# A change to a kernel

A Trainium2 kernel in raw Bass. Each change is traced through the code before it is run; then its result is given, and at the end why.

## The inputs

The reference program's inputs, by name, type and shape:

~~~text
x: float32 [2, 256, 128]
ctx_1024: float32 [2, 512, 128]
mask_BxSxS2_bk1: bool [2, 256, 512]
L0_attn_ln1_g: float32 [128]
L0_attn_ln1_b: float32 [128]
L0_attn_ln_g: float32 [128]
L0_attn_ln_b: float32 [128]
L0_attn_w1_w: float32 [128, 128]
L0_attn_w1_b: float32 [128]
L0_attn_v1_w: float32 [128, 128]
L0_attn_v1_b: float32 [128]
L0_attn_w2_w: float32 [128, 128]
L0_attn_w2_b: float32 [128]
L0_attn_conv_w: float32 [128, 1, 3]
L0_attn_dt_w: float32 [128, 128]
L0_attn_dt_b: float32 [128]
L0_attn_Bp_w: float32 [128, 16]
L0_attn_Bp_b: float32 [16]
L0_attn_Cp_w: float32 [128, 16]
L0_attn_Cp_b: float32 [16]
L0_attn_A_log: float32 [128, 16]
L0_attn_D_p: float32 [128]
L0_attn_ln2_g: float32 [128]
L0_attn_ln2_b: float32 [128]
L0_attn_ff1_w: float32 [128, 384]
L0_attn_ff1_b: float32 [384]
L0_attn_ff2_w: float32 [384, 128]
L0_attn_ff2_b: float32 [128]
L0_xattn_cos: float32 [512, 32]
L0_xattn_sin: float32 [512, 32]
L0_xattn_ln_lat_g: float32 [128]
L0_xattn_ln_lat_b: float32 [128]
L0_xattn_ln_ctx_g: float32 [128]
L0_xattn_ln_ctx_b: float32 [128]
L0_xattn_Wq: float32 [128, 1024]
L0_xattn_Wkv: float32 [128, 2048]
L0_xattn_Wo: float32 [1024, 128]
L0_xattn_bo: float32 [128]
L0_ffn_router_w: float32 [8, 128]
L0_ffn_expert_w1: float32 [8, 512, 128]
L0_ffn_expert_w2: float32 [8, 128, 512]
L1_attn_Wd_q_w: float32 [128, 64]
L1_attn_Wd_q_b: float32 [64]
L1_attn_Wu_q_w: float32 [64, 128]
L1_attn_Wu_q_b: float32 [128]
L1_attn_Wq_r_w: float32 [64, 128]
L1_attn_Wq_r_b: float32 [128]
L1_attn_Wk_r_w: float32 [128, 128]
L1_attn_Wk_r_b: float32 [128]
L1_attn_Wd_kv_w: float32 [128, 64]
L1_attn_Wd_kv_b: float32 [64]
L1_attn_Wu_k_w: float32 [64, 128]
L1_attn_Wu_k_b: float32 [128]
L1_attn_Wu_v_w: float32 [64, 128]
L1_attn_Wu_v_b: float32 [128]
L1_attn_Wo_w: float32 [128, 128]
L1_attn_Wo_b: float32 [128]
L1_xattn_Wq: float32 [128, 16, 8]
L1_xattn_bq: float32 [16, 8]
L1_xattn_Wk: float32 [128, 16, 8]
L1_xattn_bk: float32 [16, 8]
L1_xattn_Wv: float32 [128, 16, 8]
L1_xattn_bv: float32 [16, 8]
L1_xattn_Wo: float32 [16, 8, 128]
L1_xattn_bo: float32 [128]
L1_ffn_gate_w: float32 [32, 128]
L1_ffn_e_bias: float32 [32]
L1_ffn_up_w: float32 [32, 64, 128]
L1_ffn_down_w: float32 [32, 128, 64]
L1_ffn_shared_up_w: float32 [256, 128]
L1_ffn_shared_down_w: float32 [128, 256]
~~~

## The kernel

This version passes the check below. Parts that the changes do not touch are left out, as marked.

~~~python
from contextlib import ExitStack
import numpy as np
from concourse import mybir
P = 128
D = 128
B, T = 2, 256
N = B * T
NJ = N // P
CS = 512
NC_TILES = B * CS // P
STATE = 16
GD = P // STATE
# ... lines 13 to 44 left out
def program(nc, a, out):
# ... lines 46 to 48 left out
    with ctx:
# ... lines 50 to 113 left out
        rstd = sb("rstd", [P, len(NORMS), NC_TILES])
        vareps = sb("vareps", [P, NC_TILES])
        neghalf = sb("neghalf", [P, NC_TILES])
        xT = sb("xT", [P, N])
        cv = sb("cv", [P, 2, N])
        dtmp = sb("dtmp", [P, 3, N])
        mid = region("mid", 6144)
        x1p = mid(0, [P, B, T + 2])
        xc = mid(516, [P, N])
        gate = mid(1028, [P, N])
        Bn = mid(1540, [P, N])
        Cn = mid(2052, [P, N])
        dl = mid(2564, [P, 2, N])
        dparts = mid(3588, [P, 2, PARTS, N], bf16)
        nA = sb("nA", [P, 2, NG])
        big1, big2 = region("big1", 8192), region("big2", 8192)
        dA = big1(0, [P, 2, N])
        hs = big1(2048, [P, 4, N])
        hC = big1(4096, [P, 8, N])
        ffh = big2(0, [P, FF, N])
        quads = big2(4096, [PARTS * 32, 2, D // 32, N], bf16)
        ctx_r = region("ctx_r", 3 * 1024)
        rope0 = ctx_r(0, [P, 2, CS])
        cxnT = ctx_r(1024, [P, B * CS])
        cx = ctx_r(2048, [P, NC_TILES, D])
        parts1 = {"qa": ctx_r(0, [P, PARTS, N], bf16), "ka": ctx_r(768, [P, PARTS, N], bf16),
                  "qx": ctx_r(0, [P, PARTS, N], bf16), "kx": ctx_r(1536, [P, PARTS, B * CS], bf16)}
        sel_s = ctx_r(1536, [PARTS * 32, 4, P], bf16)
        sel_k = ctx_r(1792, [PARTS * 32, 4, P], bf16)
        fours = attn_w(2 * C1 * P, [PARTS * 32, H // 4, N], bf16)
        fours_k = big2(4096, [PARTS * 32, H // 4, N], bf16)
        ones_sb = big2(3700, [P, PARTS * H * B * CS // P], bf16)
        ones_col = sb("ones_col", [P, 1])
        half_x = [big1(4096 * half, [P, 4096])[64:P] for half in range(2)]
        late_hidden, first_hidden = big1(2048, [P, 2048])[64:P], big1(0, [P, 2048])[64:P]
        cxT = ctx_r(2048, [P, B * CS])
        kT0 = [big1(1024 * c, [P, B * CS]) if c < 2 else mid(5120 - 1024 * (c - 2), [P, B * CS])
               for c in range(NPAIR)]
        kt1 = (dtmp[:, 0, :], dtmp[:, 2, :])
        kt2 = (dtmp[:, 1, :], big1(3584, [P, CS]))
        qT0 = big1(4096, [P, 2, N])
        ex = big1(5120, [P, 3, 1024])
        v0 = late(0, [P, NPAIR, NC_TILES, 2, DH0])
        esum = big2(1536, [P, 2, 2 * T])
        etot = big2(2560, [P, 2, 2 * T])
        ones0 = big2(3584, [P, DH0])
        rden = sb("rden", [P, NJ, H])
        aoT = big2(4096, [P, NPAIR, N])
        sc0 = sb("sc0", [P, NJ, 2 * E0])
        top0 = sb("top0", [P, NJ, 8])
        pick0 = sb("pick0", [P, NJ, 8])
        mark0 = sb("mark0", [P, NJ, 2 * E0])
        g0 = sb("g0", [P, 4, NJ, E0])
        den0 = sb("den0", [P, 2, NJ])
        eh0 = big1(0, [P, 2, F0, N])
        eh0_half = big1(0, [P, 2, F0, T])
        ks = {"a": big2(0, [P, H, N], bf16), "x": big1(0, [P, H, B * CS], bf16)}
        kxf = big2(4096, [P, B * CS])
        kxr = big2(4096 + B * CS, [P, B * CS])
        ex1 = big2(4096, [P, 3, 1024])
        qf = mid(0, [P, 2, N])
        latent = mid(1024, [P, N])
        nm = mid(2048, [HB, 2, T])
        nmp = mid(3072, [HB, 2, PARTS, T], bf16)
        og = mid(3840, [P, H // 4, N])
        mx = {"a": sb("mx_a", [P, NJ, H]), "x": sb("mx_x", [P, NJ, H])}
        ao1 = x2[:, :, :].rearrange("p j (h d) -> p j h d", h=H)
        aoT1 = w_mix[:, 0:NJ, :].rearrange("p a b -> p (a b)")
        mq8 = mid(0, [P, NJ, CS], u8)
        mk8 = mid(512, [P, B, CS // P, T], u8)
        mq = big2(7168, [P, NJ, CS], bf16)
        mk = sel(0, [P, B, CS // P, T], bf16)
        lg1 = late(6400, [P, 4, NJ, E1])
        r1 = sb("r1", [P, 2, NJ, 16])
        sel1 = w_ff[:, 0:4, :].rearrange("p a (j e) -> p (a j) e", e=64).rearrange(
            "p (i j) e -> p i j e", i=2)
        t1 = sb("t1", [P, 4, NJ, 8])
        pr1 = sb("pr1", [P, 4, NJ, 16])
        cmb = sb("cmb", [P, NJ, E1])
        act_table = sb("act_table", [P, 1])
# ... lines 194 to 201 stand in the diff
            "pool": [("ka", 0, 1), ("ka", 0, 2), ("ka", 0, 3), ("qa", 0, 2), ("qa", 0, 3),
                     ("ka", 1, 1), ("ka", 1, 2), ("ka", 1, 3), ("qa", 1, 1), ("qa", 1, 2), ("qa", 1, 3),
                     ("qx", 0, 1), ("qx", 0, 2), ("qx", 0, 3), ("qx", 1, 1), ("qx", 1, 2), ("qx", 1, 3)],
        }
        scr_kx = nc.dram_tensor("parts_kx", [P, PARTS, B * CS], bf16, kind="Internal").ap()
        ones_rows = nc.dram_tensor("ones_rows", [PARTS, H, B * CS], bf16, kind="Internal").ap()
        ld = {k: sem(f"loaded_{k}") for k in (
            "x", "vec", "rowv", "ident", "mix", "sel", "cx", "cxT", "ff", "rope0", "x0", "e0", "a1",
            "x1", "mask", "e1", "sel_s", "dn0")}
        norm_var = sem("norm_var")
        norm_rstd = sem("norm_rstd")
        norm_out = sem("norm_out")
        consts = sem("consts")
        dve_own, act_own, pool_own = sem("dve_own"), sem("act_own"), sem("pool_own")
        S = {k: sem(k) for k in (
            "w1_ps", "v1_ps", "x1p_done", "conv_done", "xc_done", "gate_done",
            "dt_ps", "z_done", "BC_ps", "BC_done", "lg_done", "delta_parts", "dx_parts",
            "delta_done", "delta_rest", "second_quads", "late_quads",
            "spread_d", "spread_x", "dA_done", "dBx_done", "scan_done", "hC_done", "y_ps",
            "yv_done", "mo_ps", "res_ready", "x2_done", "ff_ps", "ff_act", "ff2_ps",
            "cxnT_ps", "cxnT_done",
            "k0_ps", "k0_mul", "k0_done", "q0_ps", "q0_done", "v0_ps", "v0_done", "s0_ps", "e0_exp",
            "e0_clip", "e0_used", "e0_sum", "e0_tot", "o0_ps", "o0_norm", "y0_ps",
            "xT_ps", "xT_done", "r0_ps", "r0_max", "r0_exp", "up0_ps", "up0_act", "dn0_ps",
            "dn0_acc", "stored",
            "cdown_ps", "cdown_done", "qk_ps", "qk_done", "va_ps", "va_done",
            "kx_ps", "kx_done", "vx_ps", "vx_done", "mask_done",
            "g1_ps", "g1_exp", "cmb_done", "cmbT_ps", "cms_done", "up1_ps", "relu_done", "cb_ps",
            "h1_done", "sq_done", "y1_ps", "ones",
            "scratch", "x_stack", "x_zero0", "x_zero1", "fours_pool", "fours_dve", "fours_act", "nm_ps", "ones_col", "sel_k", "a_k_parts",
            "x_k_parts")}
        for L in "ax":
            for k in ("q_parts", "spread_ps", "spread", "smax_ps",
                      "redmax", "mT_ps", "nm_done", "nm_stack0", "nm_stack1", "s_ps", "e_exp",
                      "e_used", "o_sb",
                      "oT_ps", "o_norm", "aT_ps", "aT_done", "y_ps"):
                S[f"{L}_{k}"] = sem(f"{L}_{k}")
        def tiles_of(name):
            return NC_TILES if name == "ctx" else NJ // B if name in HALVES else NJ
        def normed_tiles(name, j=None):
            tiles = [tiles_of(n) for n in NORMS[:NORMS.index(name) + 1]]
            return sum(tiles) if j is None else sum(tiles[:-1]) + j + 1
        def own(eng, chain):
            count = [0]
            def link(ins, beside=None):
                count[0] += 1
                at = count[0]
                ins.then_inc(chain, 1)
                if beside:
                    beside()
                eng.wait_ge(chain, at)
            return link
        ORDER = ([(0, 0), (0, 1), (1, 0), (1, 1), (2, 0), (3, 0), (2, 1), (3, 1)]
                 + [(q, i) for i in (2, 3) for q in range(4)])
        QUADS = ([(0, 0, 1), (0, 0, 2), (0, 1, 1), (0, 1, 2), (1, 0, 1), (0, 2, 1), (1, 1, 1), (1, 2, 1)]
                 + [(0, 2, 2)] + [(1, i, 2) for i in range(PARTS)]
                 + [(kind, i, q) for q in (3, 0) for kind in range(2) for i in range(PARTS)])
        QUAD_SEMS = {1: ("second_quads", 1), 2: ("late_quads", 1), 3: ("second_quads", 2), 0: ("late_quads", 2)}
        SUMMED = ((0, 2, 4, 5), (1, 3, 6, 7), (8, 9, 10, 11), (12, 13, 14, 15))
        KEYS = {"a": T, "x": CS}
        GROUP = {"a": 8, "x": 4}
        AHEAD = {"a": 16, "x": 18}
        FIRST_BANKS = {"a": (1, 2), "x": (6, 7, 2, 3)}
        def groups(L):
            return B * H // GROUP[L]
        def heads_of(L, k):
            b, i = divmod(k, H // GROUP[L])
            return b, GROUP[L] * i
        def row_steps(L):
            return 2 * GROUP[L] * KEYS[L] // 512
        def row_of(L, m):
            k, i = divmod(m, row_steps(L))
            b, h = heads_of(L, k)
            return b, i % 2, h + i // 2 * (512 // KEYS[L])
        def first_slots(L):
            slots = []
            for m in range(AHEAD[L]):
                slots.append(("row", m))
                if L == "a" and (m + 1) % row_steps(L) == 0:
                    slots.append(("max", m // row_steps(L)))
# ... lines 282 to 284 left out
        def later_slots(L):
            slots, m, last = [], AHEAD[L], groups(L)
            k = sum(kind == "max" for kind, _ in first_slots(L))
            for n in range(B * (H // 4) * KEYS[L] // P):
# ... lines 289 to 292 left out
                for i in range(m, min(m + rate, last * row_steps(L))):
                    slots.append((n, ("row", i)))
# ... lines 295 to 311 left out
        def before_in_bank(L, slot):
            placed = placed_slots(L)
            at = [s for _, s, _ in placed].index(slot)
# ... lines 315 to 611 left out
        def _(act):
# ... lines 613 to 691 left out
            evac0(0, "q")
            for c in range(NPAIR):
                for u in range(4):
                    n = 4 * c + u
                    act.wait_ge(S["s0_ps"], n + 1)
                    if n >= 3:
                        act.wait_ge(S["e0_used"], n - 2)
                        act.wait_ge(S["e0_sum"], n - 2)
                    nc.scalar.activation(ex[:, n % 3, :].rearrange("p (r n) -> p r n", r=2),
                                         ps[:, 2 * (n % 2):2 * (n % 2) + 2, :], ACT.Exp
                                         ).then_inc(S["e0_exp"], 1)
                    if c < NPAIR - 1:
                        if u == 1:
                            evac0(c + 1, "q")
            for i in range(2):
                act.wait_ge(S["kx_ps"], i + 1)
                nc.scalar.activation(kxf[:, i * 512:(i + 1) * 512], ps[:, 4 + i, :], ACT.Identity,
                                     bias=v("bk")).then_inc(S["kx_done"], 1)
            to_cols(xT[:], 0, "xT_ps", "xT_done", n=4)
            act.wait_ge(S["r0_max"], 1)
            nc.scalar.activation(g0[:, 1], g0[:, 0], ACT.Exp).then_inc(S["r0_exp"], 1)
            def gelu0(k, cs=()):
                for c in cs if cs else range(F0 if k < WHOLE else F0 // 2):
                    act.wait_ge(S["up0_ps"], ups0(k) + c + 1)
                    if k >= 2:
                        act.wait_ge(S["dn0_ps"], k - 1)
                    dst = (eh0[:, k % 2, c, :] if k < WHOLE else
                           eh0_half[:, k % 2, 2 * c:2 * c + 2, :].rearrange("p c t -> p (c t)"))
                    nc.scalar.activation(dst, ps[:, up_bank0(k, c), :], ACT.Gelu
                                         ).then_inc(S["up0_act"], 1)
            def front_cols(b):
                act.wait_ge(S["xT_ps"], 5 + b)
                nc.scalar.activation(xT[:, b * T:(b + 1) * T], FRONT[b]["xT"], ACT.Copy
                                     ).then_inc(S["xT_done"], 1)
            def front_latent(b):
                act.wait_ge(S["cdown_ps"], b + 1)
                nc.scalar.activation(latent[:, b * T:(b + 1) * T], FRONT[b]["cdown"], ACT.Identity,
                                     bias=v("Wd_b")).then_inc(S["cdown_done"], 1)
            for k in range(NU0 - 2):
                gelu0(k)
            front_cols(0)
            gelu0(NU0 - 2, (0,))
            front_latent(0)
            gelu0(NU0 - 2, (1,))
            gelu0(NU0 - 1)
            def gather_four(b):
                cols = slice(b * T, (b + 1) * T)
                act.wait_ge(S["a_k_parts"], PARTS * (b + 1))
                for i in range(PARTS):
                    ins = nc.scalar.activation(fours_k[32 * i:32 * i + 32, 0, cols],
                                               parts1["ka"][0:32, i, cols], ACT.Copy)
                ins.then_inc(S["fours_act"], 1)
            def exp_late(L, n):
                scale = 1.0 / float(np.sqrt(np.float32(H + 64 + 64))) if L == "a" else 1.0
                act.wait_ge(S[f"{L}_s_ps"], n + 1)
                if n >= 3:
                    act.wait_ge(S[f"{L}_e_used"], n - 2)
                nc.scalar.activation(ex1[:, n % 3, :].rearrange("p (r n) -> p r n", r=2),
                                     ps[:, 2 * (n % 2):2 * (n % 2) + 2, :], ACT.Exp, scale=scale
                                     ).then_inc(S[f"{L}_e_exp"], 1)
            def attend_a():
                def spread(n):
                    kind, b, f = SPREADS[n]
                    act.wait_ge(S["a_spread_ps"], n + 1)
                    bank = spread_bank(n)
                    four = ps[:, bank:bank + 2, :].rearrange("p a (h t) -> p (a h) t", h=2)
                    if kind == "q":
                        ins = nc.scalar.activation(qs[:, b, 4 * f:4 * f + 4, :], four, ACT.Copy)
                    else:
                        ins = nc.scalar.activation(ks["a"][:, 4 * f:4 * f + 4, b * T:(b + 1) * T], four,
                                                   ACT.Identity, bias=ones_col[:])
                    ins.then_inc(S["a_spread"], 1)
                act.wait_ge(S["ones_col"], 1)
                gather_four(0)
                for n in range(6):
                    spread(n)
                front_cols(1)
                spread(6)
                spread(7)
                front_latent(1)
# ... lines 772 to 781 stand in the diff
                        if kind == "max":
                            minus_max("a", i, bank)
                    if n == BESIDE["a"]["aT"] + 1:
                        attended_cols("a", 0)
                half_cols("a", 0)
                attended_cols("a", 1)
            def spread_x(n, bank):
                b, h = divmod(2 * n, H)
                act.wait_ge(S["x_spread_ps"], n + 1)
                nc.scalar.activation(qs[:, b, h:h + 2, :],
                                     ps[:, bank, :].rearrange("p (h t) -> p h t", h=2), ACT.Copy
                                     ).then_inc(S["x_spread"], 1)
            def minus_max(L, k, bank):
                act.wait_ge(S[f"{L}_mT_ps"], k + 1)
                if k >= 2:
                    act.wait_ge(S[f"{L}_nm_done"], PARTS * (k - 1))
                nc.scalar.activation(nm[0:GROUP[L], k % 2, :], ps[0:GROUP[L], bank, 0:T], ACT.Copy,
                                     scale=-1.0).then_inc(S["nm_ps"], 1)
            def attend_x():
                for n in spreads_x(-1):
                    spread_x(n, 4 + n % 2)
                for (kind, i), bank in slots_beside("x", None):
                    if kind == "max":
                        minus_max("x", i, bank)
                        continue
                    for n in spreads_x(i):
                        spread_x(n, 4 + n % 2)
                    if i == SECOND["xT"]:
                        half_cols("a", 1)
                for n in range(B * (H // 4) * KEYS["x"] // P):
                    exp_late("x", n)
                    for (kind, i), bank in slots_beside("x", n - 1) if n else ():
                        if kind == "max":
                            minus_max("x", i, bank)
                    if n == BESIDE["x"]["aT"] + 1:
                        attended_cols("x", 0)
                    if n == BESIDE["x"]["xT"] + 1:
                        half_cols("x", 0)
                    if n == BESIDE["x"]["router"] + 1:
                        gate_exp(0)
            def attended_cols(L, b):
                act.wait_ge(S[f"{L}_aT_ps"], b + 1)
                nc.scalar.activation(aoT1[:, b * T:(b + 1) * T], chain(L, b, 0), ACT.Copy
                                     ).then_inc(S[f"{L}_aT_done"], 1)
            def half_cols(L, b):
                act.wait_ge(S["xT_ps"], 7 + 2 * "ax".index(L) + b)
                nc.scalar.activation(xT[:, b * T:(b + 1) * T], chain(L, b, 0), ACT.Copy
                                     ).then_inc(S["xT_done"], 1)
            def gate_exp(b):
                act.wait_ge(S["g1_ps"], b + 1)
                nc.scalar.activation(lg1[:, 0, 2 * b:2 * b + 2],
                                     chain("x", b, 1)[:, 0:2 * E1].rearrange("p (j e) -> p j e", j=2),
                                     ACT.Exp, scale=-1.0).then_inc(S["g1_exp"], 1)
            def relu(b, u):
                i = NU * b + u
                act.wait_ge(S["up1_ps"], i + 1)
                nc.scalar.activation(rl[:, i % 4, :], ps[:, UP1[i % 4], :], ACT.Relu
                                     ).then_inc(S["relu_done"], 1)
            def square(b, u):
                i = NU * b + u
                act.wait_ge(S["relu_done"], i + 1)
                nc.scalar.activation(hidden(b, u), rl[:, i % 4, :], ACT.Square
                                     ).then_inc(S["sq_done"], 1)
            attend_a()
            attend_x()
            for u in range(NU):
                relu(0, u)
                if u == 0:
                    attended_cols("x", 1)
                if u == XT_AFTER:
                    half_cols("x", 1)
                if u == ROUTER_AFTER:
                    gate_exp(1)
                if u:
                    square(0, u - 1)
            for u in range(NU):
                relu(1, u)
                square(*((1, u - 1) if u else (0, NU - 1)))
            square(1, NU - 1)
        @block.vector
        def _(dve):
# ... lines 863 to 1174 left out
            def attend_a():
                for (kind, i), bank in slots_beside("a", None):
                    if kind != "row":
# ... lines 1178 to 1191 left out
                for n in range(B * (H // 4) * KEYS["a"] // P):
                    for (kind, i), bank in slots_beside("a", n):
                        if kind == "row":
# ... lines 1195 to 1209 left out
            def attend_x(factor):
                for (kind, i), bank in slots_beside("x", None):
                    if kind == "row":
# ... lines 1213 to 1217 left out
                for n in range(B * (H // 4) * KEYS["x"] // P):
                    for (kind, i), bank in slots_beside("x", n):
                        if kind == "row":
# ... lines 1221 to 1354 left out
        def _(pe):
            def mm(o, lhsT, rhs, start=True, stop=True, shared=False):
                return nc.tensor.matmul(o, lhsT, rhs, start=start, stop=stop, skip_group_check=shared)
            def idle_work(bank, n):
                for _ in range(n):
                    mm(ps[:, bank, 0:P], ident[:], ident[:])
# ... lines 1361 to 1373 left out
            idle_work(3, 20)
# ... lines 1375 to 1379 left out
            idle_work(3, 10)
# ... lines 1381 to 1387 left out
            idle_work(2, 20)
# ... lines 1389 to 1553 left out
            idle_work(1, 10)
# ... lines 1555 to 1610 left out
            def values_a():
                pe.wait_ge(S["qk_done"], 3)
                for j in range(NJ):
                    ins = mm(ps[:, 0, j * D:(j + 1) * D], latent[64:128, j * P:(j + 1) * P],
                             w_u1[64:128, 1, :])
                ins.then_inc(S["va_ps"], 1)
            def spread_a(n):
                kind, b, f = SPREADS[n]
                for who in ("act", "dve", "pool"):
                    if (kind + "a", b, f) in GATHERED[who]:
                        at = GATHERED[who].index((kind + "a", b, f)) + 1
                        pe.wait_ge(S[f"fours_{who}"], PARTS * at if who == "pool" else at)
                if n == 0:
                    pe.wait_ge(S["sel_k"], PARTS)
                    pe.wait_ge(S["qk_done"], 2)
                if n == H // 2:
                    pe.wait_ge(S["a_spread"], n)
                elif n >= 2:
                    pe.wait_ge(S["a_spread"], n - 1)
                if n == H // 2 + 1:
                    pe.wait_ge(S["qk_done"], 4)
                for r in range(4):
                    dst = pair(spread_bank(n) + r // 2, r % 2)
                    if kind == "q":
                        ins = mm(dst, sel_s[:, r, :], fours[:, f, b * T:(b + 1) * T])
                    else:
                        ins = mm(dst, sel_k[:, r, :], fours_k[:, f, b * T:(b + 1) * T])
                ins.then_inc(S["a_spread_ps"], 1)
# ... lines 1639 to 1651 left out
            spread_a(0)
            down0(NU0 - 1)
            def used(L, slot):
                kind, i = slot
                if kind == "row":
# ... lines 1657 to 1659 left out
            def rows(L, m, bank):
                b, q, h0 = row_of(L, m)
                j = 2 * b + q
                if L == "a":
                    pe.wait_ge(S["a_spread"], max(SPREADS.index((kind, b, h0 // 4)) for kind in "kq") + 1)
# ... lines 1665 to 1689 left out
            def fill_slot(L, slot, bank, idle=0):
                kind, i = slot
                before = before_in_bank(L, slot)
                if before:
                    used(L, before)
                if kind == "row":
                    idle_work(bank, idle)
                    rows(L, i, bank)
                else:
                    max_cols(L, i, bank)
            def logits(L, n, halves=(0, 1)):
                nk = KEYS[L] // P
                b, g, k = n // (4 * nk), n // nk % 4, n % nk
                if n >= 2:
                    pe.wait_ge(S[f"{L}_e_exp"], n - 1)
                group = (16 * b + 4 * g) // GROUP[L]
                if k == 0 and 4 * g % GROUP[L] == 0:
                    pe.wait_ge(S[f"{L}_nm_stack{group % 2}"], 16 * PARTS * (group // 2 + 1))
                for r in halves:
                    bank = 2 * (n % 2) + r
                    for i in range(2):
                        h = 4 * g + 2 * r + i
                        ins = mm(ps[:, bank, i * T:(i + 1) * T],
                                 ks[L][:, h, b * KEYS[L] + k * P:b * KEYS[L] + (k + 1) * P],
                                 qs[:, b, h, :], L == "a" or i == 0, L == "a", L == "x")
                    if L == "x":
                        for i in range(2):
                            ins = mm(ps[:, bank, i * T:(i + 1) * T], neg_i[:], mk[:, b, k, :],
                                     False, i == 1, True)
                if 1 in halves:
                    ins.then_inc(S[f"{L}_s_ps"], 1)
            def values(L, n):
                nk = KEYS[L] // P
                b, g, k = n // (4 * nk), n // nk % 4, n % nk
                i = n // nk
                pe.wait_ge(S[f"{L}_e_exp"], n + 1)
                if k == 0 and i >= 2:
                    pe.wait_ge(S[f"{L}_o_sb"], i - 1)
                for r in range(4):
                    ins = mm(ps[32 * r:32 * r + 32, 4 + i % 2, 0:T],
                             v1[L][:, b * nk + k, 2 * DH * (4 * g + r):2 * DH * (4 * g + r) + 32],
                             ex1[:, n % 3, r * T:(r + 1) * T],
                             k == 0, k == nk - 1)
                ins.then_inc(S[f"{L}_e_used"], 1)
            def out_rows(L, b, gs):
                if b == 0:
                    used(L, ("max", groups(L) - 1))
                elif L == "x":
                    pe.wait_ge(S["x_o_norm"], 2)
                for g in gs:
                    pe.wait_ge(S[f"{L}_o_sb"], 4 * b + g + 1)
                    for q in range(2):
                        j = 2 * b + q
                        ins = nc.tensor.transpose(ps[:, TURNED_BANKS[L][b][q], g * P:(g + 1) * P],
                                                  og[:, g, j * P:(j + 1) * P], ident[:])
                if gs[-1] == H // 4 - 1:
                    ins.then_inc(S[f"{L}_oT_ps"], 1)
            def attended_cols(L, b):
                pe.wait_ge(S[f"{L}_o_norm"], 2 * (b + 1))
                for q in range(2):
                    ins = nc.tensor.transpose(
                        chain(L, b, 0)[:, q * P:(q + 1) * P],
                        ao1[:, 2 * b + q, :, :].rearrange("p h d -> p (h d)"), ident[:])
                ins.then_inc(S[f"{L}_aT_ps"], 1)
            def attended_rows(L, b):
                pe.wait_ge(S[f"{L}_aT_done"], b + 1)
                w = w_a1[:, 384:512] if L == "a" else w_x1[:, 3, :]
                for q in range(2):
                    j = 2 * b + q
                    ins = mm(chain(L, b, 1)[:, q * D:(q + 1) * D], aoT1[:, j * P:(j + 1) * P], w)
                ins.then_inc(S[f"{L}_y_ps"], 1)
            def half_cols(L, b):
                name = f"post{3 + 'ax'.index(L)}_{b}"
                for q in range(2):
                    pe.wait_ge(norm_out, normed_tiles(name, q))
                    ins = nc.tensor.transpose(chain(L, b, 0)[:, q * P:(q + 1) * P],
                                              x[:, 2 * b + q, :], ident[:])
                ins.then_inc(S["xT_ps"], 1)
            def queries(b):
                pe.wait_ge(S["xT_done"], 7 + b)
                mm(chain("a", b, 1), w_x1[:, 0, :], xT[:, b * T:(b + 1) * T]
                   ).then_inc(S["qk_ps"], 1)
            def attend_a():
                total = B * (H // 4) * KEYS["a"] // P
                for n in (1, 2, 3, 4):
                    spread_a(n)
# ... lines 1776 to 1786 stand in the diff
                        front_cols(1)
# ... lines 1788 to 1806 stand in the diff
                pe.wait_ge(S["a_spread"], len(SPREADS))
                logits("a", 0)
                for n in range(total):
                    if n + 1 < total:
                        logits("a", n + 1)
                    for slot, bank in slots_beside("a", n):
                        fill_slot("a", slot, bank)
                    if n == TURNED["a"]:
                        out_rows("a", 0, range(H // 4))
                    if n == BESIDE["a"]["aT"]:
                        attended_cols("a", 0)
                    if n == total - 1:
                        out_rows("a", 1, range(H // 4 - 1))
                    values("a", n)
                    if n == BESIDE["a"]["y"]:
                        attended_rows("a", 0)
            def attend_x():
                total = B * (H // 4) * KEYS["x"] // P
                half_cols("a", 0)
                out_rows("a", 1, (H // 4 - 1,))
                queries(0)
                attended_cols("a", 1)
                attended_rows("a", 1)
                idle_work(2, 8)
                pe.wait_ge(S["a_o_sb"], 2 * (H // 4))
                for n in spreads_x(-1):
                    spread_x(n, 4 + n % 2)
                pe.wait_ge(S["mask_done"], 2)
                pe.wait_ge(S["vx_done"], 2)
                pe.wait_ge(S["x_stack"], 2 * 16 * (PARTS * PARTS + 1))
                for slot, bank in slots_beside("x", None):
                    fill_slot("x", slot, bank, 1)
                    if slot[0] == "row":
                        for n in spreads_x(slot[1]):
                            pe.wait_ge(S["x_spread"], n - 1)
                            spread_x(n, 4 + n % 2)
                        if slot[1] == SECOND["xT"]:
                            half_cols("a", 1)
                        if slot[1] == SECOND["q"]:
                            queries(1)
                logits("x", 0)
                pe.wait_ge(S["x_spread"], H)
                used("x", first_in("x", (2, 3)))
                for n in range(total):
                    beside = slots_beside("x", n)
                    for slot, bank in beside[:1]:
                        fill_slot("x", slot, bank)
                    if n + 1 < total:
                        logits("x", n + 1, (0,))
                    for slot, bank in beside[1:2]:
                        fill_slot("x", slot, bank)
                    if n + 1 < total:
                        logits("x", n + 1, (1,))
                    for slot, bank in beside[2:]:
                        fill_slot("x", slot, bank)
                    if n == TURNED["x"]:
                        out_rows("x", 0, range(H // 4))
                    if n == total - 2:
                        pe.wait_ge(S["xT_done"], 9)
                        pe.wait_ge(S["g1_exp"], 1)
                        out_rows("x", 1, range(H // 4 - 1))
                    if n == BESIDE["x"]["aT"]:
                        attended_cols("x", 0)
                    if n == BESIDE["x"]["y"]:
                        attended_rows("x", 0)
                    if n == BESIDE["x"]["xT"]:
                        half_cols("x", 0)
                    if n == BESIDE["x"]["router"]:
                        router(0)
                    values("x", n)
                out_rows("x", 1, (H // 4 - 1,))
                up1(0, 0)
                up1(0, 1)
                weights_cols(0)
                attended_cols("x", 1)
                up1(0, 2)
                attended_rows("x", 1)
            def router(b):
                pe.wait_ge(ld["e1"], 80)
                pe.wait_ge(S["xT_done"], 9 + b)
# ... lines 1887 to 2062 left out
~~~

## The check

Each version is built for the chip and then run in the instruction-level simulator with its race detector on. The run must end, and the outputs must be finite and agree with the reference within bounds. A version can fail by a data race, a semaphore race, a deadlock, NaN or inf, wrong values, a read of memory that it has not written, or a refusal by the build. The simulator fills memory that was never written with NaN and refuses most reads of bytes that still belong to an earlier tile.

## Change 1, to the kernel above

~~~diff
--- before.py
+++ after.py
@@ -194,8 +194,8 @@
         hh = big2(0, [P, B, C1 // 2, 2 * T])
         hsh = big1(0, [P, B, 2 * T])
         ps = ctx.enter_context(nc.psum_tensor("ps", [P, 8, 512], f32))
-        SPREADS = [(kind, b, f) for b in range(B)
-                   for kind, f in (("k", 0), ("k", 1), ("q", 0), ("k", 2), ("q", 1), ("k", 3), ("q", 2), ("q", 3))]
+        SPREADS = ([(s[0], 0, int(s[1])) for s in ("k0", "k1", "q0", "k2", "q1", "k3", "q2", "q3")]
+                   + [(s[0], 1, int(s[1])) for s in ("k0", "k1", "k2", "k3", "q0", "q1", "q2", "q3")])
         GATHERED = {
             "act": [("ka", 0, 0), ("ka", 1, 0)],
             "dve": [("qa", 0, 0), ("qa", 0, 1), ("qa", 1, 0), ("qx", 0, 0), ("qx", 1, 0)],
@@ -772,10 +772,9 @@
                 minus_max("a", 0, dict(first_banks("a"))["max", 0])
                 set_table(ACT.Exp)
                 gather_four(1)
-                for n in range(8, 15):
+                for n in range(8, 16):
                     spread(n)
                 minus_max("a", 1, dict(first_banks("a"))["max", 1])
-                spread(15)
                 for n in range(B * (H // 4) * KEYS["a"] // P):
                     exp_late("a", n)
                     for (kind, i), bank in slots_beside("a", n - 1) if n else ():
@@ -1776,11 +1775,10 @@
                 pe.wait_ge(S["dn0_acc"], NU0)
                 for slot, bank in slots_beside("a", None):
                     if slot == ("row", 8):
-                        spread_a(8)
-                        spread_a(9)
-                        idle_work(1, 16)
-                        spread_a(10)
-                    fill_slot("a", slot, bank, 2)
+                        idle_work(1, 8)
+                        for n in (8, 9, 10, 11):
+                            spread_a(n)
+                    fill_slot("a", slot, bank, 1 if slot in (("row", 0), ("row", 1), ("row", 8)) else 0)
                     if slot == ("row", 1):
                         spread_a(5)
                     if slot == ("row", 3):
@@ -1788,19 +1786,14 @@
                         spread_a(6)
                     if slot == ("row", 5):
                         spread_a(7)
+                    if slot == ("row", 6):
                         front_products(1)
                     if slot == ("max", 0):
                         latent_products(1)
-                    if slot == ("row", 9):
-                        spread_a(11)
-                    if slot == ("row", 11):
-                        spread_a(12)
-                    if slot == ("row", 13):
-                        spread_a(13)
-                        values_a()
-                    if slot == ("row", 15):
-                        spread_a(14)
+                    if slot in (("row", 9), ("row", 11), ("row", 13)):
+                        spread_a(12 + (slot[1] - 9) // 2)
                 spread_a(15)
+                values_a()
                 for slot, bank in slots_beside("a", None)[-2:]:
                     used("a", slot)
                 pe.wait_ge(S["va_done"], 1)
~~~

### Trace

1. The hunks, in order.
 - `SPREADS`: the b = 1 half becomes k0 k1 k2 k3 q0 q1 q2 q3 (indices 8 to 15). The b = 0 half is unchanged.
 - ScalarE `attend_a`: `spread(15)` now comes before `minus_max("a", 1, ...)`.
 - TensorE `attend_a`, before row 8: `idle_work(1, 8)` and then spreads 8 to 11. Formerly spreads 8 and 9 came first, then `idle_work(1, 16)`, then 10. The `idle` counts of `fill_slot` change from 2 to 1 or 0.
 - `front_products(1)` moves from after row 5 to after row 6.
 - Spreads 12, 13 and 14 follow rows 9, 11 and 13. `values_a()` (bank 0, `va_ps`) moves after `spread_a(15)`.

2. Does the new `SPREADS` order starve `rows`? It waits for `a_spread` at `max(SPREADS.index((kind, b, h0 // 4)) for kind in "kq") + 1`. For "a", GROUP is 8, so with H = 16 group 0 is b=0 heads 0 to 7 and group 1 is b=0 heads 8 to 15. `row_steps("a")` is 2*8*256/512 = 8.
 - Row 0: f = 0, indices 0 and 2, waits for 3.
 - Row 4: h0 = 4, f = 1, indices 1 and 4, waits for 5. Spreads 0 to 4 are issued before the loop.
 - Row 8: h0 = 8, f = 2, indices 3 and 6, waits for 7. Spread 6 stands before it, between rows 3 and 5.
 - Rows 12 to 15: f = 3, indices 5 and 7, wait for 8. Spread 7 follows row 5.
 None of the first 16 rows needs a b = 1 spread, so the reorder starves nothing here. Later rows run after `pe.wait_ge(S["a_spread"], len(SPREADS))`.

3. Do the gathers come in an order that suits the new spreads? Spread 8 is ("k", 1, 0), second in the "act" list, so it waits for `fours_act` at 2. Spreads 9, 10 and 11 are ("ka",1,1), ("ka",1,2), ("ka",1,3), entries 6, 7 and 8 of the "pool" list. Spread 12 is ("qa",1,0), third on "dve"; 13 to 15 are pool entries 9 to 11. The demands rise in list order. ScalarE uses the same `SPREADS[n]` for its destination, so both ends agree.

4. Do the paced waits close into a cycle? Spread 8 waits for `a_spread` at 8, spread 9 also for 8 plus `qk_done` at 4, spread 10 for 9, spread 11 for 10, spread 14 for 13, spread 15 for 14. ScalarE runs `minus_max("a", 0)`, `gather_four(1)`, then spreads 8 to 15. `minus_max` needs `a_mT_ps` at 1, which slot ("max", 0) gives before row 8. Every printed demand points backwards in both queues.

5. The ScalarE swap: `spread(15)` waits for `a_spread_ps` at 16, and TensorE issues `spread_a(15)` after the loop, with ("max", 1) already issued. `minus_max("a", 1)` then waits for `a_mT_ps` at 2, already given. TensorE's `used` waits on the last two slots come after `spread_a(15)`, so they do not hold back what ScalarE needs. No cycle in these lines.

6. `front_products(1)` after row 6: ScalarE's `front_cols(1)`, spreads 6 and 7, and `front_latent(1)` need spreads 6 and 7 first, issued after rows 3 and 5. `latent_products(1)` still follows ("max", 0), later than `front_products(1)`. This order agrees.

7. `values_a()` writes `ps[:, 0, ...]`, after a wait for `qk_done` at 3. TensorE still waits for `va_done` at 1 before the logits. Does the evacuating engine wait for `va_ps` ahead of a row reduction that ("max", 1) needs? Those VectorE lines are left out, so this stays open and is not counted as a fault.

8. The moved `idle_work(1, 8)`. It executes `mm(ps[:, bank, 0:P], ident[:], ident[:])`, eight writes of bank 1, columns 0 to 127, all partitions. `idle_work` itself has no wait. Who last held bank 1, and has its reader finished?
 `FIRST_BANKS["a"]` is (1, 2). `first_slots("a")` gives rows 0 to 7, ("max", 0), rows 8 to 15, ("max", 1): 18 slots. Placement code is left out, but two banks taken in turn give row 0 bank 1, row 1 bank 2, row 6 bank 1, row 7 bank 2, ("max", 0) bank 1, row 8 bank 2. The closing `slots_beside("a", None)[-2:]` loop, which frees both banks through the last two slots, fits that alternation.

9. The reader of ("max", 0): `nc.scalar.activation(nm[0:GROUP[L], k % 2, :], ps[0:GROUP[L], bank, 0:T], ACT.Copy, scale=-1.0).then_inc(S["nm_ps"], 1)`. It reads partitions 0 to 7, columns 0 to 255. The idle writes overlap partitions 0 to 7, columns 0 to 127 of that bank.

10. What ordered the two before? The old sequence began with `spread_a(8)`, whose `fours_act` wait at 2 is met only by `gather_four(1)`. ScalarE issues that after `minus_max("a", 0, ...)`, and the Trainium skill's PSUM page states that ScalarE's queue is strict FIFO. So the old idle matmuls stood behind the wait that implied the read was over. In the new text the idle matmuls stand before `spread_a(8)` and lose that wait.

11. Does another wait replace it? Between ("max", 0) and the idle writes TensorE runs only `latent_products(1)`. Its body is left out; its natural input is `latent`, filled by `front_latent(1)`, which ScalarE issues before `minus_max("a", 0)`. That would not cover the later read. `fill_slot` for row 8 calls `used(before)` only after the idle work, and for row 8's own bank. No printed line waits for `nm_ps` at 1 before the idle writes.

12. The consequence on the machine: after the ("max", 0) transposes increment `a_mT_ps`, ScalarE starts reading bank 1 while TensorE goes on to identity matmuls into the same bank and quadrant. The Trainium skill's PSUM page says that a TensorE write and a ScalarE read of one bank and quadrant at once is a collision, not arbitrated by hardware. If the write lands first, the maxima are replaced as well.

13. The smaller `idle` counts after `used(before)` only remove writes; the single idle matmul for row 8 stands behind that slot's own wait and is ordered.

14. Weighing: the spread reorder, the ScalarE swap and the front move close in the printed lines. `values_a` leaves a possible hang on unseen VectorE lines. The fault supported by the printed lines is the unordered bank 1 overwrite against the `minus_max("a", 0)` read, subject to the bank alternation of step 8. The race detector should report it as a data race before any wrong value reaches the outputs.

Verdict before the run: it fails with a data race (chance of passing: 20 in 100).

### Result

The version failed with a data race.

~~~text
PsumBankConflict: PSUM bank conflict (core 0): Activation READ(ps) and the earlier PE WRITE(ps) both use PSUM bank 1, partitions 0-31, and nothing orders them: the earlier instruction is PE instruction #854 and engine Activation is only synchronized with PE instructions through #844.
Prior Instruction I-3939 :  PE Matmult out=[dt.float32@ps_set+512:[[4096, 128], [1, 128]]] in=[dt.float32@ident_set:[[128, 128], [1, 128]], dt.float32@ident_set:[[128, 128], [1, 128]]] start_tensor_calc=True stop_tensor_calc=True tile_size=(128, 128) tile_position=(0, 0) 
Current Instruction I-1213 : ACT Activation wait:S[a_mT_ps]>=1 out=[dt.float32@mid_set+2048:[[6144, 8], [1, 256]]] in=[dt.float32@ps_set+512:[[4096, 8], [1, 256]], 0, -1, 0] func=ActivationFunctionType.Copy  update:S[nm_ps]++1
~~~

## Trying a fix

Steps 8 to 11 found it: PE #854, I-3939, is an `idle_work` matmul into bank 1; I-1213 is the `minus_max` read, synchronized only through PE #844. The moved `idle_work(1, 8)` needs `nm_ps` at 1 first; waiting there keeps spreads 8 to 11 together.

~~~diff
--- before.py
+++ after.py
@@ -1776,4 +1776,5 @@
                 for slot, bank in slots_beside("a", None):
                     if slot == ("row", 8):
+                        pe.wait_ge(S["nm_ps"], 1)
                         idle_work(1, 8)
                         for n in (8, 9, 10, 11):
~~~

The first `nm_ps` increment comes from the `minus_max` read itself, so the bank 1 writes follow it. Its `a_mT_ps` at 1 is supplied before row 8, so the wait closes no printed cycle, and no count changes. The remaining risk is `values_a()` after ("max", 1): unseen VectorE lines may wait for `va_ps` before the reductions of the last rows, a deadlock the race could have hidden. A pass is likelier than not. Chance of passing: 74 in 100.

The patched version passed the check.

The run confirms that waiting for `nm_ps` at 1 orders the bank 1 writes after the read, and that `values_a()` after `spread_a(15)` ends without a deadlock in the simulator; the patched version was not run on a chip. It cures the fault. It gives up only the overlap of `idle_work(1, 8)` with ScalarE's work up to that read. The VectorE risk in the forecast was a guess at left-out lines.

## Why change 1 failed

The rule is the checker's: a TensorE write and a ScalarE read of one bank and quadrant must not be left with nothing that orders them; the Trainium skill's PSUM page says that the two at once collide without arbitration. Before the change, the `fours_act` wait inside `spread_a(8)` stood ahead of the filler matmuls and covered the read. A chip could be harmed when they overlap or when the write lands first, by wrong row maxima or `PSUM_COLLISION`; not run.

The trace in hindsight. The verdict before the run was right. Steps 8 to 11 decided it. The bank in step 8 rested on left-out placement code and an alternation; the message settles bank 1 for the read. Step 11 rested on the unseen body of `latent_products`; the message bears out its conclusion that nothing there orders the pair.

Step 6 is wrong to say that ScalarE's `front_cols(1)` needs spreads 6 and 7 first: ScalarE issues it before `spread(6)`, as TensorE issues its own `front_cols(1)` before `spread_a(6)`. Of the two front steps only `front_latent(1)` stands behind both spreads; this does not touch the fault. Step 7's doubt over `values_a()` is settled for the simulator: the patched version keeps that placement and ends.

To carry over. When filler matmuls without a wait of their own are moved ahead of an instruction that waits, check whether that wait was what ordered them after the last reader of their PSUM bank.
